# A change to a kernel

A Trainium2 kernel in raw Bass. Each change is traced through the code before it is run; then its result is given, and at the end why.

## The inputs

From the reference program:

~~~python
kernel_name = 'mk_decoder_preln_d1_seqx_r4_586e8d'
~~~

The reference program's inputs, by name, type and shape:

~~~text
x: float32 [4, 512, 256]
ctx_1024: float32 [4, 512, 256]
mask_BxS2_bk1: bool [4, 512]
L0_attn_W_Q: float32 [16, 64, 256]
L0_attn_W_K: float32 [16, 64, 256]
L0_attn_W_V: float32 [16, 64, 256]
L0_attn_W_O: float32 [16, 256, 64]
L0_xattn_Wq: float32 [256, 256]
L0_xattn_bq: float32 [256]
L0_xattn_Wk: float32 [256, 256]
L0_xattn_bk: float32 [256]
L0_xattn_Wv: float32 [256, 256]
L0_xattn_bv: float32 [256]
L0_xattn_Wo: float32 [256, 256]
L0_xattn_bo: float32 [256]
L0_ffn_wqkv: float32 [2, 256, 1536]
L0_ffn_q_scale: float32 [2, 64]
L0_ffn_k_scale: float32 [2, 64]
L0_ffn_wo: float32 [2, 512, 256]
L0_ffn_ln_g: float32 [2, 256]
L0_ffn_ln_b: float32 [2, 256]
L0_ffn_w1: float32 [2, 256, 1364]
L0_ffn_b1: float32 [2, 1364]
L0_ffn_w2: float32 [2, 682, 256]
L0_ffn_b2: float32 [2, 256]
~~~

## The kernel

This version passes the check below. Parts that the changes do not touch are left out, as marked.

~~~python
from contextlib import ExitStack
import numpy as np
import concourse.bass as bass
from concourse import mybir
F32 = mybir.dt.float32
F32R = mybir.dt.float32r
U8 = mybir.dt.uint8
ALU = mybir.AluOpType
# ... lines 9 to 14 stand in the diff
AH, ADH = 16, 64
PAIRS = AH // 2
QUADS = PAIRS // 2
QUNITS = 2 * B
XH, XDH = 16, 16
DEPTH, FH, FDH = 2, 8, 64
INNER = FH * FDH
FPAIRS = FH // 2
HID = int(D * 4 * 2 / 3)
NF = 6
FHALF = P // 2
FROWS = (124, 124, 124, 124, 122, FHALF)
FAT = [sum(FROWS[:f]) for f in range(NF + 1)]
assert FAT[NF] == HID
W_SIZE = (E2 * INNER,) * 3 + (E2 * 2 * HID, NF * D, FPAIRS * D)
W_AT = [sum(W_SIZE[:i]) for i in range(len(W_SIZE) + 1)]
W_PARTS = 11
FIRST_PART = 4
W_PART = W_AT[-1] // W_PARTS
assert W_PART * W_PARTS == W_AT[-1]
W = 128
QK_SCALE = 8.0
NEG = -1e30
LN_EPS = 1e-5
# ... lines 39 to 52 stand in the diff
RUN_FIRST = 24
RUN_SECOND = 18
WINDOWS = {"Sa": (0, 1), "Sb": (2, 3)}
def loc_at(w):
    return 0 if w == 0 else P + LOC * (w - 1)
def constants():
    ident = np.eye(P, dtype=np.float32)
    i = np.arange(P)[:, None]
    j = np.arange(P)[None, :]
    causal = np.zeros((P, S), np.float32)
    causal[:, S - P:] = np.where(j <= i, 0.0, NEG)
    local = np.concatenate([np.where(i <= j, 0.0, NEG), np.where(j <= i, 0.0, NEG)], 1).astype(np.float32)
    heads = (i // XDH == j // XDH).astype(np.float32)
    half = np.arange(0, FDH, 2, dtype=np.float32)
    inv_freq = (1.0 / np.float32(10000.0) ** (half / np.float32(FDH))).astype(np.float32)
# ... lines 68 to 70 left out
    base = ((half + np.float32(0.4 * FDH)) / np.float32(1.4 * FDH)).astype(np.float32)
# ... lines 72 to 78 left out
    shift = np.zeros((P, 2, P), np.float32)
    shift[:, 0, :] = i == j - 1
    shift[P - 1, 1, 0] = 1.0
    return {"c_ident": ident, "c_causal": causal, "c_local": local, "c_heads": heads, "c_shift": shift,
            "c_rot": np.ascontiguousarray(rot)}
def build(nc, a, out, x2_dram, w_dram, tab_dram):
    with ExitStack() as ctx:
        def sem(name):
            return ctx.enter_context(nc.semaphore(name))
        def sbt(stack, name, shape, dt=F32):
            return stack.enter_context(nc.sbuf_tensor(name, shape, dt))
        psum = [ctx.enter_context(nc.psum_tensor(f"psum{i}", [P, 512], F32)) for i in range(8)]
        full = [sem(f"full{i}") for i in range(8)]
        read = [sem(f"read{i}") for i in range(8)]
        ident = sbt(ctx, "ident", [P, P])
# ... lines 94 to 133 left out
        kvs = sbt(r2, "kvs", [P, 2, E2, P])
# ... lines 135 to 149 left out
        r1 = ExitStack()
        aw = sbt(r1, "aw", [P, 3, E2, 2 * P])
# ... lines 152 to 157 left out
        probs = sbt(r1, "probs", [P, 2, 2, TRI_AT[T]])
        pT = sbt(r1, "pT", [P, 2, TRI_AT[T]])
# ... lines 160 to 164 left out
        r1 = ExitStack()
        ctxT = sbt(r1, "ctxT", [P, 2, E2, S])
        kv = sbt(r1, "kv", [P, 2, T, 2 * D])
        xn = sbt(r1, "xn", [P, 2, T, D])
# ... lines 169 to 177 left out
        wo = sbt(ctx, "wo", [P, FPAIRS, D])
# ... lines 179 to 209 left out
        tab = sbt(ctx, "tab", [P, 4, T, FDH])
# ... lines 211 to 233 left out
        s_exp, s_prob = sem("s_exp"), sem("s_prob")
# ... lines 235 to 259 left out
        x2_ld = [sem(f"x2_ld{b}") for b in range(B)]
        fin_done, out_st = sem("fin_done"), sem("out_st")
        NU = PAIRS * B
        count = [0] * 8
        plan = {}
        def take(key, bank):
            plan[key] = (bank, count[bank])
            count[bank] += 1
        STEPS = DEPTH * B
        SET1 = 3
        UNITS = STEPS * FPAIRS
# ... lines 271 to 321 stand in the diff
                   "Sb2@1 Tqk0@2")
        STEP_DVE = ("Tqk3 Tb2@-1 Sa0 fb3@-1 q0@1 w20@-2 Sb0 k0@1 Ta3@-1 q1@1 w21@-2 Tb3@-1 fa0 Sa1 k1@1 Sb1 "
                    "wo0@-1 fb0 wo1@-1 fa1 stats@-1 Ta0 norm@-1 Tb0 Sa2 apply@-1 Tqk0@1 fb1 Sb2 hnT@-1 q2@1 "
                    "Ta1 k2@1 Tb1 Sa3 Tqk1@1 hid0@-1 Sb3 hs0@-1 hid1@-1 hid2@-1 hs1@-1 q3@1 hs2@-1 fa2 "
                    "hid3@-1 k3@1 hs3@-1 hid4@-1 Tqk2@1 hid5@-1 hs4@-1 hs5@-1 fb2 Ta2 fa3 hT@2")
        STEP_ACT = ("Tqk0@1 AV0 q2@1 v1@1 hnT@-1 ea2 k2@1 Ta1 v2@1 eb2 Tb1 hid0@-1 hs0@-1 hid1@-1 Tqk1@1 "
                    "hid2@-1 hs1@-1 hs2@-1 q3@1 hid3@-1 k3@1 Tqk2@1 hs3@-1 hid4@-1 hid5@-1 hs4@-1 hs5@-1 Ta2 "
                    "ea3 hT@2 eb3 Tqk3@1 AV1 q0@2 Tb2 v3@1 k0@2 q1@2 Ta3 AV2 ea0@1 Tb3 k1@2 eb0@1 AV3 Ta0@1 "
                    "ea1@1 Tb0@1 v0@2 eb1@1")
        STEP_POOL = ("k3@1 fb2 fa3 fb3 q0@2 fa0@1 k0@2 fb0@1 fa1@1 norm fb1@1 q1@2 k1@2 q2@2 k2@2 q3@2 fa2@1")
        CLOSE_PE = ("T.29.0 hnT.6 Sa.31 T.29.1 w1.6.0 w1.6.1 Sb.31 AV.29 T.30.0 w1.6.2 T.30.1 w1.6.3 w1.6.4 "
                    "AV.30 T.31.0 wo_early.7.0 T.31.1 w1.6.5 AV.31 wo_early.7.1 wo.7.0 wo.7.1 sh.7 w2.6.0 "
                    "hnT.7 w2.6.1 w1.7.0 w1.7.1 w1.7.2 w1.7.3 w1.7.4 w1.7.5 w2.7.0 w2.7.1")
        CLOSE_DVE = ("soft.27.1 Tqk.7.3 w2.5.0 T.26.1 Sa.28 T.27.0 Sb.28 T.27.1 soft.28.0 Sa.29 Sb.29 w2.5.1 "
                     "soft.28.1 soft.29.0 T.28.0 wo.6.0 wo.6.1 stats.6 norm.6 T.28.1 Sa.30 apply.6 T.29.0 "
                     "soft.29.1 Sb.30 hnT.6 soft.30.0 Sa.31 w1.6.0 T.29.1 w1.6.1 Sb.31 soft.30.1 T.30.0 "
                     "soft.31.0 T.30.1 w1.6.2 w1.6.3 soft.31.1 T.31.0 w1.6.4 T.31.1 hs.6.0 hs.6.1 hs.6.2 "
                     "hs.6.3 w1.6.5 hs.6.4 wo.7.0 wo.7.1 hs.6.5 stats.7 norm.7 apply.7 hnT.7 w2.6.0 w2.6.1 "
                     "w1.7.0 w1.7.1 hs.7.0 w1.7.2 hs.7.1 w1.7.3 w1.7.4 hs.7.2 hs.7.3 w1.7.5 hs.7.4 hs.7.5 "
                     "w2.7.0 w2.7.1")
        CLOSE_ACT = ("AV.28 T.29.0 hnT.6 T.29.1 exp.30.0 w1.6.0 w1.6.1 exp.30.1 AV.29 T.30.0 exp.31.0 w1.6.2 "
                     "w1.6.3 T.30.1 exp.31.1 AV.30 T.31.0 hs.6.0 w1.6.4 hs.6.1 T.31.1 w1.6.5 hs.6.2 hs.6.3 "
                     "AV.31 hs.6.4 hs.6.5 hnT.7 w1.7.0 hs.7.0 w1.7.1 w1.7.2 w1.7.3 hs.7.1 w1.7.4 hs.7.2 "
                     "hs.7.3 w1.7.5 hs.7.4 hs.7.5")
        CLOSE_POOL = ("sum.0 soft.30.1 soft.31.0 soft.31.1 last.6 norm.7 last.7 sum.1")
        MLP = ("stats", "sh", "norm", "apply", "hnT", "hT")
# ... lines 348 to 368 left out
        def unit_items(cycle, u):
            items = []
            for token in cycle.split():
# ... lines 372 to 384 left out
                if what == "part" and 0 <= n - FIRST_PART < DEPTH * W_PARTS:
                    items.append((what, n - FIRST_PART))
                if what == "aw" and j == QUNITS - 1 and c < QUADS - 1:
# ... lines 388 to 402 left out
        pe_order = order_of(START_PE, UNIT_PE, ENTRY_PE, STEP_PE, CLOSE_PE)
        dve_order = order_of(START_DVE, UNIT_DVE, ENTRY_DVE, STEP_DVE, CLOSE_DVE)
        act_order = order_of(START_ACT, UNIT_ACT, ENTRY_ACT, STEP_ACT, CLOSE_ACT)
        pool_order = order_of(START_POOL, UNIT_POOL, ENTRY_POOL, STEP_POOL, CLOSE_POOL)
        norm_no = {key: i for i, key in enumerate(k for k in dve_order if k[0] in ("xn", "norm2", "y"))}
        assert [k[1:] for k in dve_order if k[0] in ("xs", "awo", "xw")] == [k[1:] for k in norm_no]
# ... lines 409 to 411 left out
        def turn(key, which):
            take(key, banks[which][turns[which] % len(banks[which])])
            turns[which] += 1
        for what, *at in pe_order:
            if what == "xT":
                for e in range(E2):
                    turn((what, at[0], e), "e")
            if what in ("pk", "pq", "pv"):
                turn((what, at[0]), "p")
            if what in S_PARTS:
                for k in S_PARTS[what]:
# ... lines 423 to 431 stand in the diff
            if what == "kv":
                for t in range(T):
                    turn(("kv", at[0], t), "c")
            if what == "KV":
                turn((what, *at), "x")
            if what in ("xq", "xo", "xw"):
                for e in range(2):
                    turn((what, at[0], e), "x")
            if what in ("x1T", "hT", "hnT"):
                for e in range(E2):
                    turn((what, at[0], e), "t")
            if what == "qkv":
                turn((at[2], at[0], at[1]), "g")
            if what == "wo" and at[0] < STEPS - 1 or what in ("wo_early", "w2"):
                turn((what.split("_")[0], *at), "g")
            if what == "w1":
                turn(("w1g", *at), "g")
                if at[1] < NF - 1:
                    turn(("w1a", *at), "g")
                else:
                    plan["w1a", at[0], at[1]] = plan["w1g", at[0], at[1]]
            if what == "sh":
                turn(("sh", *at), "g")
            if what == "Tqk":
                turn(("Tq", *at), "t")
                turn(("Tk", *at), "t")
            if what == "T":
                turn(("T", *at, 0), "t")
                turn(("T", *at, 1), "t")
            if what == "AV":
                turn(("O", at[0]), "g")
# ... lines 463 to 468 stand in the diff
                pe.wait_ge(read[bank], n)
            return psum[bank]
        def wait_full(eng, use):
            bank, n = use
            eng.wait_ge(full[bank], n + 1)
            return psum[bank]
        def wait_read(eng, use):
            bank, n = use
            eng.wait_ge(read[bank], n + 1)
        def wait_early(eng):
            wait_full(eng, plan["KV", B - 1])
            wait_full(eng, plan["x1T", B - 1, 1])
# ... lines 481 to 484 left out
        def _(sp):
            def quad_weights(c):
                sp.dma_start(aw[:, :, :, :], a["w_quads"][c]).then_inc(ld_aw, 16)
# ... lines 488 to 490 left out
            sp.dma_start(ident[:, :], a["c_ident"]).then_inc(ld_const, 16)
# ... lines 492 to 497 left out
            for t, src in ((xwq, "xwq"), (xwkv, "xwkv"), (xwo, "xwo")):
                sp.dma_start(t[:, :, :], a[src].rearrange("(k p) e -> p k e", p=P)).then_inc(ld_xw, 16)
# ... lines 500 to 518 left out
            def layer_wo(l):
                sp.dma_start(flat(wo[:, :, :]), a["w_all"][l, :, W_AT[5]:W_AT[6]]).then_inc(ld_lwo, 16)
            def layer_tab(l):
                sp.dma_start(tab[:, :, :, :].rearrange("p a t d -> p (a t d)"), tab_dram[l]).then_inc(ld_tab, 16)
# ... lines 523 to 552 left out
            wait_full(sp, plan["pv", NU - 1])
# ... lines 554 to 559 left out
            for b in range(B):
                if b >= 2:
                    wait_full(sp, plan["kv", b - 2, T - 1])
# ... lines 563 to 567 left out
            wait_full(sp, plan["awo", B - 1, 1])
            for c in range(3):
                layer_wqkv_hi(0, c)
            wait_read(sp, plan["kv", B - 1, T - 1])
            layer_tab(0)
            sp.dma_start(local[:, :], a["c_local"]).then_inc(ld_local, 16)
            for b in range(B):
                wait_read(sp, plan["xw", b, 0])
                wait_read(sp, plan["xw", b, 1])
# ... lines 577 to 599 left out
            for tp in range(2):
                wait_read(sp, plan["wo", B - 1, tp])
# ... lines 602 to 611 left out
            for b in range(B):
                dst = out[b].rearrange("(t p) e -> p t e", p=P)
                if b < B - 2:
                    sp.wait_ge(fin_done, b + 1)
                    sp.dma_start(dst, y[:, b, :, :]).then_inc(out_st, 16)
                else:
                    for tp in range(2):
                        wait_read(sp, plan["w2", STEPS - B + b, tp])
                        rows = slice(2 * tp, 2 * tp + 2)
                        sp.dma_start(dst[:, rows], y[:, b, rows, :]).then_inc(out_st, 16)
            sp.wait_ge(out_st, 16 * (B + 2))
        @block.gpsimd
        def _(pool):
# ... lines 625 to 633 left out
            def probabilities(u, h):
# ... lines 635 to 638 left out
                ins.then_inc(s_prob, 1)
# ... lines 640 to 643 left out
            def add_output_bias(b):
                if b == 0:
                    pool.wait_ge(ld_xw, 16 * 8)
                pool.wait_ge(ln_done, norm_no["norm2", b] + 1)
# ... lines 648 to 683 left out
            def ones_for_bias():
                wait_full(pool, plan["xw", B - 1, 1])
# ... lines 686 to 704 left out
            for what, *at in pool_order:
# ... lines 706 to 727 left out
                if what == "norm":
# ... lines 729 to 731 left out
                if what == "sum":
                    final_sum(*at)
        @block.scalar
        def _(act):
            def copy(dst, src):
                return act.activation(dst, src, ACT.Copy)
            def round_weights_of_quad(c, i):
                act.wait_ge(ld_aw, 16 * c + 16)
                copy(aw_hi[:, i], aw[:, i]).then_inc(a_hi, 1)
            def round_norm(b):
                for e in range(E2):
                    bank = wait_full(act, plan["xT", b, e])
                    copy(xnT_hi[:, b, e, :], bank[:, :]).then_inc(x_hi, 1)
            def round_q(u):
                bank = wait_full(act, plan["pq", u])
                copy(qh[:, :], bank[:, :]).then_inc(q_hi, 1)
            def round_k(u):
                bank = wait_full(act, plan["pk", u])
                copy(kh[:, :], bank[:, :]).then_inc(k_hi, 1)
            def evac_v(u):
                bank = wait_full(act, plan["pv", u])
                b, i = divmod(u % QUNITS, 2)
                copy(v[:, b % 2, 2 * i:2 * i + 2, :], bank[:, :].rearrange("p (t c) -> p t c", c=2 * P))\
                    .then_inc(read[plan["pv", u][0]], 1)
            def exponentials(u, h):
                act.wait_ge(s_neg, 2 * u + (h + 1))
                for i in range(T):
                    pr = probs[:, u % 2, h, TRI_AT[i]:TRI_AT[i + 1]]
                    ins = act.activation(pr, pr, ACT.Exp, bias=negmax[:, u % 2, h, i:i + 1], scale=ADH ** -0.5,
# ... lines 761 to 772 stand in the diff
                    copy(xnT[:, e, b, :], bank[:, :]).then_inc(read[plan["x1T", b, e][0]], 1)
            def keys(b):
                act.wait_ge(k_min, b + 1)
                act.activation(ktmp[:, :, :], ktmp[:, :, :], ACT.Exp).then_inc(k_exp, 1)
                act.wait_ge(k_fin, b + 1)
                act.activation(ktmp[:, :, :], kf[:, b % 2, :, :], ACT.Square).then_inc(k_sq, 1)
                act.wait_ge(k_ss, b + 1)
                act.activation(knorm[:, b % 2, :, :], knorm[:, b % 2, :, :], ACT.Sqrt).then_inc(k_sqrt, 1)
            def queries(s):
                for e in range(E2):
                    bank = wait_full(act, plan["xq", s, e])
                    act.activation(qr[:, e, :], bank[:, :], ACT.Relu, bias=xbq[:, e:e + 1]).then_inc(q_relu, 1)
                for e in range(E2):
                    wait_read(act, plan["xq", s, e])
# ... lines 787 to 792 left out
            def evac_xo(b):
                for e in range(E2):
                    use = plan["xo", b, e]
                    bank = wait_full(act, use)
                    copy(oxT[:, b % 2, e, :], bank[:, :]).then_inc(read[use[0]], 1)
            def round_part(i):
# ... lines 799 to 801 left out
                copy(w_half[:, i % 2, :], w_raw[:, i % 2, :]).then_inc(part_hi, 1)
            def evac_hT(m):
                for e in range(E2):
                    bank = wait_full(act, plan["hT", m, e])
                    copy(hT_hi[:, e, e:S + e], bank[:, :]).then_inc(h_hi, 1)
            def qkv_tile(m, t, what):
                use = plan[what, m, t]
                bank = wait_full(act, use)
                if what == "v":
                    copy(lv[:, m % 2, t, :], bank[:, :]).then_inc(read[use[0]], 1)
# ... lines 812 to 816 left out
            def evac_tq(m, t):
                use = plan["Tq", m, t]
                src = wait_full(act, use)[:, :].rearrange("p (j s) -> p j s", s=P)
                dst = lqT[:, t] if m % 2 else lqT[:, :, t]
                copy(dst, src).then_inc(read[use[0]], 1)
# ... lines 822 to 830 left out
            def evac_T(u, h):
                use = plan["T", u, h, 0]
                bank = wait_full(act, use)
                copy(lpT[:, h, 0:S], bank[:, :]).then_inc(read[use[0]], 1)
            def evac_O(u):
                use = plan["O", u]
                bank = wait_full(act, use)
                copy(loT[:, FPAIRS - 1 - u % FPAIRS, :], bank[:, :]).then_inc(read[use[0]], 1)
# ... lines 839 to 850 left out
            def gates(m, f):
# ... lines 852 to 855 left out
                rows = FROWS[f]
                bias = b1[0:rows, m // B, 1, f:f + 1]
                if f < NF - 1:
                    act.activation(gl[0:rows, f % GELU_T, :], bank[0:rows, :], ACT.Gelu, bias=bias)\
                        .then_inc(read[use[0]], 1)
# ... lines 861 to 863 left out
            def round_hidden(m, f):
                rows = FROWS[f]
# ... lines 866 to 870 left out
                copy(hid_hi[0:rows, f, :], hid[0:rows, f, :]).then_inc(hd_hi, 1)
# ... lines 872 to 921 left out
        def _(dve):
            def norm_stats(n, src):
                for t in range(T):
                    dve.bn_stats(stats[:, n % 2, t, 0:6], src[:, t, :]).then_inc(ln_stats, 1)
# ... lines 926 to 928 left out
            def norm_apply(n, src, dst):
                dve.wait_ge(ln_mv, T * (n + 1))
                dve.wait_ge(ln_rstd, n + 1)
                for t in range(T):
                    ins = dve.tensor_scalar(dst[:, t, :], src[:, t, :], mv[:, n % 2, t, 0:1], rstd[:, n % 2, t:t + 1],
                                            ALU.subtract, ALU.mult)
                ins.then_inc(ln_done, 1)
            def rest_of_norm(b):
                for e in range(E2):
                    use = plan["xT", b, e]
                    bank = wait_full(dve, use)
                    dve.wait_ge(x_hi, E2 * b + e + 1)
                    dve.tensor_tensor(xnT_lo[:, b, e, :], bank[:, :], xnT_hi[:, b, e, :], ALU.subtract)\
                        .then_inc(read[use[0]], 1)
            def rest_of_weights_of_quad(c, i):
                dve.wait_ge(a_hi, 3 * c + (i + 1))
                dve.tensor_tensor(aw_lo[:, i], aw[:, i], aw_hi[:, i], ALU.subtract).then_inc(a_lo, 1)
            def rest_of_q(u):
                use = plan["pq", u]
                bank = wait_full(dve, use)
                dve.wait_ge(q_hi, u + 1)
                dve.tensor_tensor(ql[:, :], bank[:, :], qh[:, :], ALU.subtract).then_inc(read[use[0]], 1)
            def rest_of_k(u):
                use = plan["pk", u]
                bank = wait_full(dve, use)
                if u == 0:
                    dve.wait_ge(k_zero, 1)
                dve.wait_ge(k_hi, u + 1)
                dve.tensor_tensor(kl[:, :], bank[:, :], kh[:, :], ALU.subtract).then_inc(read[use[0]], 1)
            def masked_scores(u, part):
                if u == 0 and part == "sA":
                    dve.wait_ge(ld_causal, 16)
                for k in S_PARTS[part]:
                    for h in range(2):
                        bank = wait_full(dve, plan["s", u, h, k])
                        at = 0
                        for i in S_TILES[k]:
                            ins = dve.tensor_tensor_reduce(
                                probs[:, u % 2, h, TRI_AT[i]:TRI_AT[i + 1]], bank[:, at:at + TRI[i]],
                                causal[:, S - TRI[i]:S], 1.0, -3e38, ALU.add, ALU.max, rowmax[:, u % 2, h, i:i + 1])
                            at += TRI[i]
                        ins.then_inc(read[plan["s", u, h, k][0]], 1)
                if part == "sA":
                    return
                for h in range(2):
                    for k in range(3):
                        wait_read(dve, plan["s", u, h, k])
                    dve.tensor_scalar(negmax[:, u % 2, h, :], rowmax[:, u % 2, h, :], -ADH ** -0.5, None, ALU.mult)\
                        .then_inc(s_neg, 1)
            def inverse_sums(u, h):
# ... lines 979 to 990 stand in the diff
                bank = wait_full(dve, use)
                dve.tensor_copy(zT[:, b, pair, :], bank[:, :]).then_inc(read[use[0]], 1)
            def stats_of_x(b):
                dve.wait_ge(ld_x[b], 16)
                norm_stats(norm_no["xn", b], x[:, b])
            def normalize_x(b):
                if b >= 2:
                    wait_full(dve, plan["xT", b - 2, 0])
                    wait_full(dve, plan["xT", b - 2, 1])
                norm_apply(norm_no["xn", b], x[:, b], xn1[:, b % 2])
            def kept_keys():
                dve.wait_ge(ld_xw, 16 * 8)
                dve.tensor_scalar(xkeep[:, :, :], xmask[:, :, :], -1.0, 1.0, ALU.mult, ALU.add).then_inc(k_keep, 1)
            def add_attention(b):
                dve.wait_ge(ld_x[b], 32)
                for tp in range(2):
                    use = plan["awo", b, tp]
                    bank = wait_full(dve, use)
                    xs = x[:, b, 2 * tp:2 * tp + 2, :]
                    dve.tensor_tensor(xs, bank[:, :].rearrange("p (t e) -> p t e", e=D), xs, ALU.add)\
                        .then_inc(read[use[0]], 1)
            def norm2_stats(b):
                wait_read(dve, plan["awo", b, 0])
                wait_read(dve, plan["awo", b, 1])
                norm_stats(norm_no["norm2", b], x[:, b])
            def norm2_apply(b):
                if b >= 2:
                    wait_full(dve, plan["x1T", b - 2, 0])
                    wait_full(dve, plan["x1T", b - 2, 1])
                norm_apply(norm_no["norm2", b], x[:, b], xn[:, b % 2])
            def add_kv_bias(b):
                for t in range(T):
                    use = plan["kv", b, t]
                    bank = wait_full(dve, use)
                    dve.tensor_tensor(kv[:, b % 2, t, :], bank[:, :], xbkv[:, :], ALU.add).then_inc(read[use[0]], 1)
                for t in range(T):
                    wait_read(dve, plan["kv", b, t])
                dve.tensor_scalar(ktmp[:, :, :], kv[:, b % 2, :, 0:D], 0.0, None, ALU.min).then_inc(k_min, 1)
            def keys(b):
# ... lines 1030 to 1033 left out
                norm = knorm[:, b % 2, :, :]
# ... lines 1035 to 1038 left out
                dve.tensor_scalar(norm, norm, NORM_EPS, None, ALU.max).then_inc(k_rec, 1)
                dve.wait_ge(k_rec, 3 * b + 1)
                dve.reciprocal(norm, norm).then_inc(k_rec, 1)
# ... lines 1042 to 1044 left out
                dve.tensor_tensor(norm, norm, keep, ALU.mult).then_inc(k_rec, 1)
# ... lines 1046 to 1050 left out
            def mask_kv(b):
# ... lines 1052 to 1055 left out
                ins.then_inc(read[use[0]], 1)
            def queries(s):
                for e in range(E2):
# ... lines 1059 to 1061 left out
                    dve.tensor_scalar(qm[:, e, :], bank[:, :], xbq[:, e:e + 1], 0.0, ALU.add, ALU.min)\
                        .then_inc(read[use[0]], 1)
# ... lines 1064 to 1067 left out
            def scale_kv(s):
# ... lines 1069 to 1071 left out
                wait_read(dve, plan["KV", s])
# ... lines 1073 to 1075 left out
            def add_cross(b):
                dve.wait_ge(bo_done, b + 1)
                for tp in range(2):
                    use = plan["xw", b, tp]
                    bank = wait_full(dve, use)
                    xs = x[:, b, 2 * tp:2 * tp + 2, :]
                    dve.tensor_tensor(xs, bank[:, :].rearrange("p (t e) -> p t e", e=D), xs, ALU.add)\
                        .then_inc(read[use[0]], 1)
                for tp in range(2):
                    wait_read(dve, plan["xw", b, tp])
                norm_stats(norm_no["y", b], x[:, b])
            def tables(l):
                H = FDH // 2
                dst = (tab_first, rot)[l]
# ... lines 1090 to 1098 left out
            def evac_hT(m):
                for e in range(E2):
# ... lines 1101 to 1103 left out
                    dve.tensor_tensor(hT_lo[:, e, e:S + e], bank[:, :], hT_hi[:, e, e:S + e], ALU.subtract)\
                        .then_inc(read[use[0]], 1)
            def qkv_tile(m, t, what):
# ... lines 1107 to 1114 left out
                src = bank[:, :].rearrange("p (h d) -> p h d", d=FDH)
# ... lines 1116 to 1122 left out
                dve.tensor_tensor(rb[:, i, :].rearrange("p (h a d) -> p h a d", a=2, d=FDH // 2), swapped, sin,
                                  ALU.mult).then_inc(read[use[0]], 1)
# ... lines 1125 to 1132 left out
            def evac_tk(m, t):
                use = plan["Tk", m, t]
                bank = wait_full(dve, use)
                dst = lkT[:, t] if m % 2 else lkT[:, :, t]
                dve.tensor_copy(dst, bank[:, :].rearrange("p (j s) -> p j s", s=P)).then_inc(read[use[0]], 1)
# ... lines 1138 to 1142 left out
            def local_scores(u, part):
                m, j = divmod(u, FPAIRS)
                for h in range(2):
# ... lines 1146 to 1148 left out
                    for w in WINDOWS[part]:
                        lo, hi = loc_at(w), loc_at(w + 1)
# ... lines 1151 to 1154 left out
                    ins.then_inc(read[use[0]], 1)
# ... lines 1156 to 1159 left out
                for h in range(2):
                    for part in WINDOWS:
                        wait_read(dve, plan["S", u, h, part])
# ... lines 1163 to 1167 left out
            def evac_T(u, h):
                use = plan["T", u, h, 1]
                bank = wait_full(dve, use)
                dve.tensor_copy(lpT[:, h, S:LOC_N], bank[:, 0:LOC_N - S]).then_inc(read[use[0]], 1)
            def add_to_y(what, m, tp):
# ... lines 1173 to 1175 left out
                dve.tensor_tensor(ys, bank[:, :].rearrange("p (t e) -> p t e", e=D), ys, ALU.add)\
                    .then_inc(read[use[0]], 1)
            def mlp_stats(m):
                for tp in range(2):
                    wait_read(dve, plan["wo", m, tp])
                for t in range(T):
                    dve.bn_stats(stats[:, 0, t, 0:6], y[:, m % B, t, 0:P]).then_inc(f_stats, 1)
            def mlp_norm(m):
                bank = wait_full(dve, plan["sh", m])
# ... lines 1185 to 1189 left out
            def mlp_apply(m):
# ... lines 1191 to 1198 left out
                ins.then_inc(read[use[0]], 1)
# ... lines 1200 to 1203 left out
            def hidden(m, f):
                use = plan["w1a", m, f]
                rows = FROWS[f]
# ... lines 1207 to 1216 left out
                dve.scalar_tensor_tensor(hid[0:rows, f, :], bank[at, :], b1[at, m // B, 0, f:f + 1],
                                         gl[at, f % GELU_T, :], ALU.add, ALU.mult).then_inc(read[use[0]], 1)
            def rest_of_hidden(m, f):
                rows = FROWS[f]
# ... lines 1221 to 1307 left out
        def _(pe):
# ... lines 1309 to 1316 left out
            def transposed_x(b):
# ... lines 1318 to 1321 left out
                pe.wait_ge(ln_done, norm_no["xn", b] + 1)
                for e in range(E2):
# ... lines 1324 to 1327 left out
                    ins.then_inc(full[use[0]], 1)
                if b == 0:
                    keep_running(RUN_SECOND)
            def project_qk(u, i):
                c, j, b, pair = unit_at(u)
                if c == 0:
                    for e in range(E2):
                        wait_read(pe, plan["xT", b, e])
                pe.wait_ge(a_lo, 3 * c + (i + 1))
                use = plan[("pk", "pq")[i], u]
                bank = wait_free(pe, use)
                cols = slice(j % 2 * P, (j % 2 + 1) * P)
                product(bank[:, :], [(w[:, i, e, cols], x[:, b, e, :]) for e in range(E2)
                                     for w, x in ((aw_hi, xnT_lo), (aw_lo, xnT_hi), (aw_hi, xnT_hi))])\
                    .then_inc(full[use[0]], 1)
            def project_v(u):
                c, j, b, pair = unit_at(u)
                pe.wait_ge(a_lo, 3 * c + 3)
                use = plan["pv", u]
# ... lines 1347 to 1352 left out
                ins.then_inc(full[use[0]], 1)
            def scores(u, part):
                if part == "sA":
                    wait_read(pe, plan["pq", u])
                    wait_read(pe, plan["pk", u])
                for k in S_PARTS[part]:
                    banks_of = [wait_free(pe, plan["s", u, h, k]) for h in range(2)]
                    at = 0
                    for i in S_TILES[k]:
                        n = max(TRI[i], LOC)
                        cols = slice(i * P, (i + 1) * P)
                        for term, (kt, qt) in enumerate(((kl, qh), (kh, ql), (kh, qh))):
                            for h in range(2):
                                rows = slice(h * ADH, (h + 1) * ADH)
                                ins = mm(banks_of[h][:, at:at + n], kt[rows, cols], qt[rows, 0:n], start=term == 0,
                                         stop=term == 2)
# ... lines 1369 to 1387 stand in the diff
                q, j, b, pair = unit_at(u)
                i = j % 2
                if i == 0:
                    wait_read(pe, plan["pv", u + 1])
                use = plan["z", u]
                bank = wait_free(pe, use)
                for c in range(T):
                    for h in range(2):
                        rows = slice(h * ADH, (h + 1) * ADH)
                        cols = slice(i * P + h * ADH, i * P + (h + 1) * ADH)
                        ins = mm(bank[rows, c * P:S], v[:, b % 2, c, cols],
                                 pT[:, h, KEYB_AT[c]:KEYB_AT[c] + KEYB[c]], start=c == 0, stop=c == T - 1)
                ins.then_inc(full[use[0]], 1)
            def attention_output(b):
# ... lines 1402 to 1404 left out
                for tp in range(2):
                    use = plan["awo", b, tp]
# ... lines 1407 to 1411 left out
                    ins.then_inc(full[use[0]], 1)
            def keys_values(b):
# ... lines 1414 to 1416 left out
                for t in range(T):
                    use = plan["kv", b, t]
                    bank = wait_free(pe, use)
                    product(bank[:, :], [(ctxT[:, b % 2, e, t * P:(t + 1) * P], xwkv[:, e, :]) for e in range(E2)])\
                        .then_inc(full[use[0]], 1)
            def norm2_T(b):
                pe.wait_ge(ln_done, norm_no["norm2", b] + 1)
                for e in range(E2):
                    use = plan["x1T", b, e]
# ... lines 1426 to 1428 left out
                    ins.then_inc(full[use[0]], 1)
            def k_t_v(b):
# ... lines 1431 to 1437 left out
                ins.then_inc(full[use[0]], 1)
            def queries(s):
                for e in range(E2):
                    wait_read(pe, plan["x1T", s, e])
                for c in range(E2):
                    use = plan["xq", s, c]
                    bank = wait_free(pe, use)
                    product(bank[:, :], [(xwq[:, e, c * P:(c + 1) * P], xnT[:, e, s, :]) for e in range(E2)])\
                        .then_inc(full[use[0]], 1)
            def cross_values(b):
                pe.wait_ge(kvs_done, 2 * (b + 1))
                for e in range(E2):
                    use = plan["xo", b, e]
                    bank = wait_free(pe, use)
                    product(bank[:, :], [(kvs[:, b % 2, e, :], qT[:, b % 2, e, :])]).then_inc(full[use[0]], 1)
            def cross_output(b):
                for e in range(E2):
                    wait_read(pe, plan["xo", b, e])
                for tp in range(2):
# ... lines 1457 to 1462 left out
                    ins.then_inc(full[use[0]], 1)
            def transposed_y(m):
# ... lines 1465 to 1470 left out
                for e in range(E2):
# ... lines 1472 to 1475 left out
                    ins.then_inc(full[use[0]], 1)
            def qkv_tile(m, t, what):
                l = m // B
                if t == 0:
                    if what == "q":
                        for e in range(E2):
                            wait_read(pe, plan["hT", m, e])
# ... lines 1483 to 1487 left out
                rows = slice(t * P, (t + 1) * P)
                product(bank[:, :], [(h[:, e, rows], w[:, c, e, :]) for e in range(E2)
                                     for h, w in ((hT_lo, wqkv_hi), (hT_hi, wqkv_lo), (hT_hi, wqkv_hi))])\
                    .then_inc(full[use[0]], 1)
            def transposed_qk(m, t):
                for i, (what, done) in enumerate((("Tq", l_q), ("Tk", l_k))):
# ... lines 1494 to 1498 left out
                    ins.then_inc(full[use[0]], 1)
            def local_scores(u, part):
# ... lines 1501 to 1504 left out
                pair = [wait_free(pe, plan["S", u, h, part]) for h in range(2)]
                at = 0
                for w in WINDOWS[part]:
                    c, d = q_at(m, j, w)
                    lo = max(w - 1, 0)
                    n = (w + 1 - lo) * P
                    keys = lkT[:, lo:w + 1, j, :] if m % 2 else lkT[:, j, lo:w + 1, :]
                    for h in range(2):
                        rows = slice(h * FDH, (h + 1) * FDH)
                        ins = mm(pair[h][:, at:at + n].rearrange("p (w k) -> p w k", k=P), lqT[rows, c, d, :],
                                 keys[rows], start=True, stop=True)
                        if w == WINDOWS[part][-1]:
                            ins.then_inc(full[plan["S", u, h, part][0]], 1)
                    at += n
            def local_transposes(u, h):
                pe.wait_ge(l_prob, 2 * u + h + 1)
                for k in range(2):
# ... lines 1522 to 1524 left out
                    for c in (2 * k, 2 * k + 1):
                        for w in range(c, min(c + 2, T)):
                            lo = loc_at(w) + (P if w == c and w else 0)
                            ins = pe.transpose(bank[:, at:at + P], lp[:, u % 2, h, lo:lo + P], ident[:, :])
                            at += P
                    ins.then_inc(full[use[0]], 1)
            def local_values(u):
# ... lines 1532 to 1538 left out
                for c in range(T):
                    n = LOC if c < T - 1 else P
                    for h in range(2):
                        rows = slice(h * FDH, (h + 1) * FDH)
# ... lines 1543 to 1545 left out
                ins.then_inc(full[use[0]], 1)
            def output_part(m, tp, pairs=range(FPAIRS)):
# ... lines 1548 to 1557 left out
                if FPAIRS - 1 in pairs:
                    ins.then_inc(full[use[0]], 1)
            def shifted_half(m):
                if m == 0:
                    pe.wait_ge(ld_shift, 16)
                for tp in range(2):
                    wait_read(pe, plan["wo", m, tp])
# ... lines 1565 to 1568 left out
                mm(bank[:, P:T * P].rearrange("p (t e) -> p t e", e=P), shift[:, 1, :], y[:, m % B, 0:T - 1, P:D],
                   start=False, stop=True, skip_group_check=True).then_inc(full[use[0]], 1)
            def transposed_norm(m):
                pe.wait_ge(f_hn, m + 1)
                for e in range(E2):
# ... lines 1574 to 1577 left out
                    ins.then_inc(full[use[0]], 1)
            def hidden_part(m, f):
# ... lines 1580 to 1583 left out
                for what in ("w1g", "w1a") if f < NF - 1 else ("w1g",):
                    rows = FROWS[f] if f < NF - 1 else P
                    lo = 2 * FAT[f] + (rows if what == "w1a" else 0)
                    use = plan[what, m, f]
                    bank = wait_free(pe, use)
                    product(bank[0:rows, :], [(w[:, e, lo:lo + rows], h[:, e, :]) for e in range(E2)
                                              for w, h in ((w1_hi, hnT_lo), (w1_lo, hnT_hi), (w1_hi, hnT_hi))])\
                        .then_inc(full[use[0]], 1)
            def krows(f):
                return FROWS[f] if f < NF - 1 else P
            def second_part(m, tp):
# ... lines 1595 to 1604 left out
                ins.then_inc(full[use[0]], 1)
# ... lines 1606 to 1656 left out
def kernel(x, ctx_1024, mask_BxS2_bk1, L0_attn_W_Q, L0_attn_W_K, L0_attn_W_V, L0_attn_W_O, L0_xattn_Wq, L0_xattn_bq,
# ... lines 1658 to 1665 left out
    def hidden_rows(w):
        parts = np.asarray(w).reshape(DEPTH, 2, HID)
        rows = np.zeros((DEPTH, P, 2, NF), parts.dtype)
# ... lines 1669 to 1682 left out
    def by_partitions(wqkv, w1, w2, wo):
        def rows(w):
# ... lines 1685 to 1716 left out
~~~

## The check

Each version is built for the chip and then run in the instruction-level simulator with its race detector on. The run must end, and the outputs must be finite and agree with the reference within bounds. A version can fail by a data race, a semaphore race, a deadlock, NaN or inf, wrong values, a read of memory that it has not written, or a refusal by the build. The simulator fills memory that was never written with NaN and refuses most reads of bytes that still belong to an earlier tile. The race detector takes semaphore waits and drains, with what follows from them, as order. Queue order serves between TensorE's matmuls and transposes, except in the row-tile case below; on another engine it does not order a compute instruction's write after an earlier compute instruction's read, whatever the distance. It also counts as data races, when nothing orders them, two engines on one PSUM bank and 32-partition quadrant, reads included; two matmuls from different row tiles of one tiling mode into one bank and quadrant; and two Pool instructions in which different Q7 cores both read or both write the same 16 partitions, the cores being counted from each operand's start partition. A wait on an engine's compute instruction covers its earlier compute instructions. Most reads of SBUF or PSUM bytes last written under another tensor's name are refused, padding included.

## Change 1, to the kernel above

~~~diff
--- before.py
+++ after.py
@@ -9,6 +9,7 @@
 ACT = mybir.ActivationFunctionType
 AX = mybir.AxisListType
 P = 128
+HP = P // 2
 B, S, D = 4, 512, 256
 T = S // P
 E2 = D // P
@@ -39,14 +40,13 @@
 NORM_EPS = 1e-12
 TRI = [P * (i + 1) for i in range(T)]
 S_TILES = ((3,), (2,), (1, 0))
-S_PARTS = {"sA": (0, 1), "sB": (2,)}
-S_BANKS = ((0, 1), (2, 3), (0, 1))
-T_BANKS = (4, 5, 2, 3, 4, 5)
-Z_BANK = 4
+S_PARTS = {"sA": (0,), "sB": (1, 2)}
+S_BANKS = ((0, 1), (2, 3), (4, 5))
+T_BANKS = ((4, 5), (2, 3), (4, 5))
 TRI_AT = [sum(TRI[:i]) for i in range(T + 1)]
 KEYB = [S - P * j for j in range(T)]
 KEYB_AT = [0, 512, 1024, 896]
-T_TILES = ((0,), (1, 3), (2,))
+T_BLOCKS = (((0, 0), (0, 1), (0, 3)), ((1, 0), (1, 1), (1, 3)), ((0, 2), (1, 2)))
 LOC = 2 * P
 LOC_N = P + LOC * (T - 1)
 GELU_T = 2
@@ -271,51 +271,47 @@
         def unit_at(u):
             c, j = divmod(u, QUNITS)
             return c, j, j // 2, 2 * c + j % 2
-        START_PE = ("xT.0 pk.0 xT.1 pq.0 pv.0 sA.0 sB.0 pk.1 pq.1 pv.1 sA.1 xT.2 sB.1 pk.2 pq.2 t.0.0 t.0.2 "
-                    "t.0.1 t.0.3 t.0.4 t.0.5 pv.2 sA.2 z.0 pq.3 sB.2 xT.3 pk.3 t.1.0 t.1.1 t.1.2 t.1.3 t.1.4 "
-                    "t.1.5")
-        START_DVE = ("xs.0 xn.0 xs.1 xT.0 aw.0.0 xn.1 aw.0.1 aw.0.2 pk.0 pq.0 xT.1 sA.0 sB.0 xs.2 pk.1 pq.1 "
-                     "xn.2 r.0.0 sA.1 r.0.1 sB.1 xT.2 pk.2 t.0.0 xs.3 pq.2 t.0.2 t.0.4 xn.3 r.1.0 sA.2 r.1.1 "
-                     "z.0 sB.2 xT.3 t.1.0 pk.3 pq.3 t.1.2 t.1.4")
-        START_ACT = ("aw.0.0 aw.0.1 xT.0 aw.0.2 pk.0 pq.0 xT.1 pv.0 e.0.0 pk.1 pq.1 pv.1 e.0.1 xT.2 pk.2 pq.2 "
-                     "t.0.1 t.0.3 t.0.5 pv.2 e.1.0 e.1.1 xT.3 pk.3 pq.3 t.1.1 t.1.3 t.1.5")
+        START_PE = ("xT.0 pk.0 xT.1 pq.0 pv.0 sA.0 sB.0 pk.1 pq.1 pv.1 sA.1 sB.1 xT.2 pk.2 pq.2 t.0.0 t.0.1 "
+                    "sA.2 t.0.2 sB.2 z.0 pv.2 xT.3 pk.3 pq.3")
+        START_DVE = ("xs.0 xn.0 xT.0 aw.0.0 aw.0.1 aw.0.2 xs.1 xn.1 pk.0 xT.1 pq.0 sA.0 sB.0 xs.2 xn.2 pk.1 "
+                     "pq.1 sA.1 r.0.0 r.0.1 sB.1 xs.3 xn.3 xT.2 pk.2 pq.2 t.0.0 t.0.2 t.0.4 sA.2 r.1.0 sB.2 "
+                     "r.1.1 z.0 xT.3 pk.3 pq.3")
+        START_ACT = ("xT.0 aw.0.0 aw.0.1 aw.0.2 pk.0 xT.1 pq.0 pv.0 e.0.0 e.0.1 pk.1 pq.1 pv.1 xT.2 e.1.0 "
+                     "pk.2 pq.2 t.0.1 t.0.3 t.0.5 e.1.1 pv.2 xT.3 pk.3 e.2.0 pq.3")
         START_POOL = ("ln.0 ln.1 ln.2 f.0.0 f.0.1 ln.3 f.1.0 f.1.1")
-        UNIT_PE = ("sA@2 z sB@2 pv@2 pk@3 pq@3 t0@1 t1@1 t2@1 t3@1 t4@1 t5@1")
-        UNIT_DVE = ("sA@2 r0@1 z sB@2 r1@1 aw2@2 pk@3 aw0@3 t0@1 pq@3 aw1@3 t2@1 t4@1")
-        UNIT_ACT = ("e0@1 e1@1 pv@2 aw2@2 pk@3 aw0@3 pq@3 aw1@3 t1@1 t3@1 part@1 t5@1")
+        UNIT_PE = ("t0 t1 sA@2 t2 sB@2 z pv@2 pk@3 pq@3")
+        UNIT_DVE = ("t0 t2 t4 sA@2 r0@1 sB@2 r1@1 z aw2@2 pk@3 aw0@3 pq@3 aw1@3")
+        UNIT_ACT = ("t1 t3 t5 e1@1 pv@2 aw2@2 pk@3 aw0@3 e0@2 pq@3 aw1@3 part@1")
         UNIT_POOL = ("f0@1 f1@1 part@1")
-        ENTRY_PE = ("sA.30 z.28 sB.30 pv.30 pk.31 pq.31 t.29.0 t.29.1 t.29.2 t.29.3 t.29.4 t.29.5 sA.31 z.29 "
-                    "sB.31 pv.31 t.30.0 t.30.1 t.30.2 t.30.3 t.30.4 t.30.5 z.30 awo.0 t.31.0 t.31.1 t.31.3 "
-                    "t.31.2 t.31.5 t.31.4 kv.0 z.31 awo.1 x1T.0 KV.0 xq.0 kv.1 awo.2 x1T.1 xq.1 kv.2 KV.1 "
-                    "x1T.2 xo.0 kv.3 xw.0 awo.3 xq.2 KV.2 xo.1 x1T.3 KV.3 hT.0 xq.3 v.0.0 q.0.0 k.0.0 xw.1 "
-                    "q.0.1 k.0.1 Tqk.0.0 q.0.2 k.0.2 v.0.1 xo.2 q.0.3 v.0.2 Tqk.0.1 k.0.3 v.0.3 hT.1 xw.2 "
-                    "xo.3 Tqk.0.2 q.1.0 k.1.0 xw.3 Tqk.0.3 v.1.0 q.1.1 v.1.1 Sa.0 v.1.2 Sb.0 Tqk.1.0 k.1.1 "
-                    "Sa.1 q.1.2 Sb.1 k.1.2 q.1.3 T.0.0 k.1.3 Tqk.1.1 Sa.2 T.0.1 v.1.3 AV.0 hT.2 Sb.2 T.1.0 "
-                    "T.1.1 Sa.3 Tqk.1.2 q.2.0 Sb.3 AV.1 T.2.0 k.2.0 Tqk.1.3 T.2.1 Sa.4 q.2.1 Sb.4 AV.2 T.3.0 "
-                    "v.2.0 Sa.5 T.3.1 k.2.1 AV.3 Sb.5 wo.0.0 wo.0.1 T.4.0 Sa.6 sh.0 T.4.1 v.2.1 Tqk.2.0 AV.4 "
-                    "Sb.6")
-        ENTRY_DVE = ("sA.30 r.29.0 z.28 sB.30 r.29.1 pk.31 t.29.0 t.29.2 pq.31 t.29.4 sA.31 r.30.0 z.29 sB.31 "
-                     "r.30.1 t.30.0 t.30.2 t.30.4 z.30 tab.0 r.31.0 r.31.1 t.31.0 awo.0 tab.1 t.31.2 t.31.4 "
-                     "kv.0 z.31 norm2.0 keys.0 awo.1 xq.0 KV.0 qadd.0 kv.1 norm2.1 kvs.0 keys.1 awo.2 norm2.2 "
-                     "xq.1 kv.2 KV.1 keys.2 kv.3 qadd.1 xw.0 kvs.1 keys.3 awo.3 y.0 xq.2 norm2.3 qadd.2 KV.2 "
-                     "kvs.2 hT.0 KV.3 xq.3 qadd.3 q.0.0 k.0.0 xw.1 q.0.1 k.0.1 q.0.2 Tqk.0.0 k.0.2 kvs.3 y.1 "
-                     "Tqk.0.1 hT.1 q.0.3 k.0.3 xw.2 q.1.0 Tqk.0.2 k.1.0 Tqk.0.3 xw.3 Sa.0 q.1.1 Sb.0 Sa.1 "
-                     "Tqk.1.0 soft.0.0 k.1.1 Sb.1 T.0.0 soft.0.1 q.1.2 Tqk.1.1 k.1.2 T.0.1 soft.1.0 y.2 "
-                     "soft.1.1 Sa.2 hT.2 Sb.2 T.1.0 q.1.3 T.1.1 Sa.3 soft.2.0 k.1.3 soft.2.1 Sb.3 Tqk.1.2 y.3 "
-                     "T.2.0 soft.3.0")
-        ENTRY_ACT = ("e.29.0 e.29.1 pv.30 pk.31 pq.31 t.29.1 t.29.3 t.29.5 e.30.0 e.30.1 e.31.0 pv.31 t.30.1 "
-                     "t.30.3 t.30.5 e.31.1 t.31.1 t.31.3 t.31.5 keys.0 x1T.0 xq.0 qadd.0 keys.1 x1T.1 xq.1 "
-                     "keys.2 xo.0 qadd.1 x1T.2 keys.3 xq.2 x1T.3 qadd.2 hT.0 xo.1 xq.3 q.0.0 qadd.3 k.0.0 "
-                     "v.0.0 q.0.1 k.0.1 q.0.2 v.0.1 xo.2 k.0.2 Tqk.0.0 v.0.2 Tqk.0.1 hT.1 q.0.3 v.0.3 k.0.3 "
-                     "xo.3 q.1.0 k.1.0 Tqk.0.2 v.1.0 Tqk.0.3 q.1.1 Tqk.1.0 v.1.1 k.1.1 exp.0.0 q.1.2 v.1.2 "
-                     "exp.0.1 T.0.0 k.1.2 exp.1.0 Tqk.1.1 T.0.1 exp.1.1 AV.0 hT.2 v.1.3 q.1.3 T.1.0 k.1.3 "
-                     "exp.2.0 T.1.1 exp.2.1 Tqk.1.2 exp.3.0 T.2.0 AV.1 Tqk.1.3 q.2.0 exp.3.1 T.2.1 k.2.0 AV.2 "
-                     "q.2.1 T.3.0 exp.4.0 T.3.1 exp.4.1 k.2.1 AV.3 v.2.0 exp.5.0 T.4.0 exp.5.1 T.4.1")
-        ENTRY_POOL = ("f.29.0 f.29.1 f.30.0 f.30.1 f.31.0 f.31.1 norm2.0 norm2.1 kvs.0 norm2.2 kvs.1 y.0 "
-                      "norm2.3 zeros.0 kvs.2 q.0.0 k.0.0 q.0.1 y.1 k.0.1 kvs.3 q.0.2 k.0.2 q.0.3 k.0.3 q.1.0 "
-                      "k.1.0 y.2 q.1.1 y.3 soft.0.0 k.1.1 soft.0.1 q.1.2 soft.1.0 soft.1.1 k.1.2 q.1.3 "
-                      "soft.2.0 k.1.3 soft.2.1 soft.3.0 soft.3.1 q.2.0 k.2.0 q.2.1 soft.4.0 soft.4.1 soft.5.0 "
-                      "norm.0 k.2.1 soft.5.1 q.2.2 k.2.2 q.2.3 soft.6.0")
+        ENTRY_PE = ("t.29.0 t.29.1 sA.31 t.29.2 sB.31 z.29 pv.31 t.30.0 t.30.1 t.30.2 z.30 awo.0 t.31.0 "
+                    "t.31.1 t.31.2 z.31 kv.0 awo.1 x1T.0 KV.0 xq.0 kv.1 awo.2 x1T.1 xq.1 kv.2 KV.1 x1T.2 "
+                    "xo.0 kv.3 xw.0 awo.3 xq.2 KV.2 xo.1 x1T.3 KV.3 hT.0 xq.3 v.0.0 q.0.0 k.0.0 xw.1 q.0.1 "
+                    "k.0.1 Tqk.0.0 q.0.2 k.0.2 v.0.1 xo.2 q.0.3 v.0.2 Tqk.0.1 k.0.3 v.0.3 hT.1 xw.2 xo.3 "
+                    "Tqk.0.2 q.1.0 k.1.0 xw.3 Tqk.0.3 v.1.0 q.1.1 v.1.1 Sa.0 v.1.2 Sb.0 Tqk.1.0 k.1.1 Sa.1 "
+                    "q.1.2 Sb.1 k.1.2 q.1.3 T.0.0 k.1.3 Tqk.1.1 Sa.2 T.0.1 v.1.3 AV.0 hT.2 Sb.2 T.1.0 T.1.1 "
+                    "Sa.3 Tqk.1.2 q.2.0 Sb.3 AV.1 T.2.0 k.2.0 Tqk.1.3 T.2.1 Sa.4 q.2.1 Sb.4 AV.2 T.3.0 v.2.0 "
+                    "Sa.5 T.3.1 k.2.1 AV.3 Sb.5 wo.0.0 wo.0.1 T.4.0 Sa.6 sh.0 T.4.1 v.2.1 Tqk.2.0 AV.4 Sb.6")
+        ENTRY_DVE = ("t.29.0 t.29.2 t.29.4 sA.31 r.30.0 sB.31 r.30.1 z.29 t.30.0 t.30.2 t.30.4 z.30 tab.0 "
+                     "r.31.0 r.31.1 awo.0 tab.1 t.31.0 t.31.2 t.31.4 z.31 kv.0 norm2.0 keys.0 awo.1 xq.0 KV.0 "
+                     "qadd.0 kv.1 norm2.1 kvs.0 keys.1 awo.2 norm2.2 xq.1 kv.2 KV.1 keys.2 kv.3 qadd.1 xw.0 "
+                     "kvs.1 keys.3 awo.3 y.0 xq.2 norm2.3 qadd.2 KV.2 kvs.2 hT.0 KV.3 xq.3 qadd.3 q.0.0 k.0.0 "
+                     "xw.1 q.0.1 k.0.1 q.0.2 Tqk.0.0 k.0.2 kvs.3 y.1 Tqk.0.1 hT.1 q.0.3 k.0.3 xw.2 q.1.0 "
+                     "Tqk.0.2 k.1.0 Tqk.0.3 xw.3 Sa.0 q.1.1 Sb.0 Sa.1 Tqk.1.0 soft.0.0 k.1.1 Sb.1 T.0.0 "
+                     "soft.0.1 q.1.2 Tqk.1.1 k.1.2 T.0.1 soft.1.0 y.2 soft.1.1 Sa.2 hT.2 Sb.2 T.1.0 q.1.3 "
+                     "T.1.1 Sa.3 soft.2.0 k.1.3 soft.2.1 Sb.3 Tqk.1.2 y.3 T.2.0 soft.3.0")
+        ENTRY_ACT = ("t.29.1 t.29.3 t.29.5 e.30.1 pv.31 e.31.0 t.30.1 t.30.3 t.30.5 e.31.1 t.31.1 t.31.3 "
+                     "t.31.5 keys.0 x1T.0 xq.0 qadd.0 keys.1 x1T.1 xq.1 keys.2 xo.0 qadd.1 x1T.2 keys.3 xq.2 "
+                     "x1T.3 qadd.2 hT.0 xo.1 xq.3 q.0.0 qadd.3 k.0.0 v.0.0 q.0.1 k.0.1 q.0.2 v.0.1 xo.2 k.0.2 "
+                     "Tqk.0.0 v.0.2 Tqk.0.1 hT.1 q.0.3 v.0.3 k.0.3 xo.3 q.1.0 k.1.0 Tqk.0.2 v.1.0 Tqk.0.3 "
+                     "q.1.1 Tqk.1.0 v.1.1 k.1.1 exp.0.0 q.1.2 v.1.2 exp.0.1 T.0.0 k.1.2 exp.1.0 Tqk.1.1 T.0.1 "
+                     "exp.1.1 AV.0 hT.2 v.1.3 q.1.3 T.1.0 k.1.3 exp.2.0 T.1.1 exp.2.1 Tqk.1.2 exp.3.0 T.2.0 "
+                     "AV.1 Tqk.1.3 q.2.0 exp.3.1 T.2.1 k.2.0 AV.2 q.2.1 T.3.0 exp.4.0 T.3.1 exp.4.1 k.2.1 "
+                     "AV.3 v.2.0 exp.5.0 T.4.0 exp.5.1 T.4.1")
+        ENTRY_POOL = ("f.30.0 f.30.1 f.31.0 f.31.1 norm2.0 norm2.1 kvs.0 norm2.2 kvs.1 y.0 norm2.3 zeros.0 "
+                      "kvs.2 q.0.0 k.0.0 q.0.1 y.1 k.0.1 kvs.3 q.0.2 k.0.2 q.0.3 k.0.3 q.1.0 k.1.0 y.2 q.1.1 "
+                      "y.3 soft.0.0 k.1.1 soft.0.1 q.1.2 soft.1.0 soft.1.1 k.1.2 q.1.3 soft.2.0 k.1.3 soft.2.1 "
+                      "soft.3.0 soft.3.1 q.2.0 k.2.0 q.2.1 soft.4.0 soft.4.1 soft.5.0 norm.0 k.2.1 soft.5.1 "
+                      "q.2.2 k.2.2 q.2.3 soft.6.0")
         STEP_PE = ("q2@1 hnT@-1 v2@1 k2@1 Ta1 Sa3 hid0@-1 Tb1 hid1@-1 Tqk1@1 Sb3 hid2@-1 q3@1 hid3@-1 k3@1 "
                    "Tqk2@1 hid4@-1 hid5@-1 AV1 Ta2 v3@1 hT@2 w20@-1 Tqk3@1 q0@2 Tb2 Sa0@1 AV2 Sb0@1 k0@2 "
                    "Ta3 q1@2 w21@-1 Tb3 k1@2 Sa1@1 AV3 Sb1@1 Ta0@1 wo0 wo1 v0@2 sh Tb0@1 v1@2 Sa2@1 AV0@1 "
@@ -423,9 +419,10 @@
                     for h in range(2):
                         take(("s", at[0], h, k), S_BANKS[k][h])
             if what == "t":
-                take((what, *at), T_BANKS[at[1]])
+                for half in range(2):
+                    take((what, at[0], 2 * at[1] + half), T_BANKS[at[1]][half])
             if what == "z":
-                take((what, *at), Z_BANK)
+                turn((what, *at), "p")
             if what == "awo":
                 for tp in range(2):
                     turn(("awo", at[0], tp), "a")
@@ -463,6 +460,13 @@
             if what in ("Sa", "Sb"):
                 take(("S", at[0], 0, what), 0)
                 take(("S", at[0], 1, what), 1)
+        def transposed(bank, n):
+            g, half = divmod(n, 2)
+            if g < 2:
+                dst = pT[:, g, 0:KEYB_AT[2]].rearrange("p (b s q) -> p b s q", s=2, q=HP)[:, :, half, :]
+                return bank[:, :].rearrange("p (b q) -> p b q", q=HP), dst
+            dst = pT[:, :, KEYB_AT[2]:TRI_AT[T]].rearrange("p h (b s q) -> p h b s q", s=2, q=HP)[:, :, :, half, :]
+            return bank[:, 0:2 * LOC // 2].rearrange("p (h b q) -> p h b q", h=2, q=HP), dst
         def wait_free(pe, use):
             bank, n = use
             if n:
@@ -761,12 +765,9 @@
                                          accum_out=den[:, u % 2, h, i:i + 1])
                 ins.then_inc(s_exp, 1)
             def evac_pT(u, n):
-                h, k = divmod(n, 3)
                 use = plan["t", u, n]
-                bank = wait_full(act, use)
-                at = KEYB_AT[T_TILES[k][0]]
-                w = sum(KEYB[j] for j in T_TILES[k])
-                copy(pT[:, h, at:at + w], bank[:, 0:w]).then_inc(read[use[0]], 1)
+                src, dst = transposed(wait_full(act, use), n)
+                copy(dst, src).then_inc(read[use[0]], 1)
             def evac_x1T(b):
                 for e in range(E2):
                     bank = wait_full(act, plan["x1T", b, e])
@@ -979,12 +980,9 @@
                 dve.wait_ge(s_exp, 2 * u + (h + 1))
                 dve.reciprocal(rden[:, u % 2, h, :], den[:, u % 2, h, :]).then_inc(s_rden, 1)
             def evac_pT(u, n):
-                h, k = divmod(n, 3)
                 use = plan["t", u, n]
-                bank = wait_full(dve, use)
-                at = KEYB_AT[T_TILES[k][0]]
-                w = sum(KEYB[j] for j in T_TILES[k])
-                dve.tensor_copy(pT[:, h, at:at + w], bank[:, 0:w]).then_inc(read[use[0]], 1)
+                src, dst = transposed(wait_full(dve, use), n)
+                dve.tensor_copy(dst, src).then_inc(read[use[0]], 1)
             def evac_z(u):
                 c, j, b, pair = unit_at(u)
                 use = plan["z", u]
@@ -1369,19 +1367,19 @@
                                 if term == 2 and i == S_TILES[k][-1]:
                                     ins.then_inc(full[plan["s", u, h, k][0]], 1)
                         at += TRI[i]
-            def transposes(u, n):
-                h, k = divmod(n, 3)
-                if k == 0:
-                    pe.wait_ge(s_prob, 2 * u + (h + 1))
-                use = plan["t", u, n]
-                bank = wait_free(pe, use)
-                at = 0
-                for c in T_TILES[k]:
-                    for i in range(c, T):
-                        lo = TRI_AT[i] + c * P
-                        ins = pe.transpose(bank[:, at:at + P], probs[:, u % 2, h, lo:lo + P], ident[:, :])
-                        at += P
-                ins.then_inc(full[use[0]], 1)
+            def transposes(u, g):
+                pe.wait_ge(s_prob, 2 * u + (1 if g == 0 else 2))
+                uses = [plan["t", u, 2 * g + half] for half in range(2)]
+                banks_of = [wait_free(pe, use) for use in uses]
+                blocks = [(h, i, c) for h, c in T_BLOCKS[g] for i in range(c, T)]
+                for n, (h, i, c) in enumerate(blocks):
+                    lo = TRI_AT[i] + c * P
+                    for half in range(2):
+                        rows = slice(half * HP, (half + 1) * HP)
+                        ins = pe.transpose(banks_of[half][:, n * HP:(n + 1) * HP], probs[rows, u % 2, h, lo:lo + P],
+                                           ident[rows, rows])
+                        if n == len(blocks) - 1:
+                            ins.then_inc(full[uses[half][0]], 1)
             def weighted_values(u):
                 for n in range(2 * 3):
                     wait_read(pe, plan["t", u, n])
~~~

### Trace

1. Hunks in the diff's order.
- `HP = 64` is added.
- `S_PARTS` becomes sA=(0), sB=(1,2). `S_BANKS[2]` moves from banks 0,1 to 4,5. `T_BANKS` becomes pairs per group. `Z_BANK` goes.
- `T_BLOCKS` replaces `T_TILES`, giving three groups.
- The START/UNIT/ENTRY orders of all four engines change.
- Planning: each `t` takes two uses (n=2g+half), and `z` turns in set "p".
- `transposed()` is new: a PSUM source view and a strided pT view.
- `evac_pT` on ACT and DVE uses it.
- PE `transposes(u, g)` issues 64-row transposes, with half 0 and half 1 in different banks.

2. Sizes. TRI_AT = 0,128,384,768,1280.
- Group 0 blocks: c=0 has 4, c=1 has 3, c=3 has 1, making 8. 8·64 = 512 columns, one full bank.
- Group 1 is the same for h=1.
- Group 2 has c=2, i=2,3 for two heads: 4 blocks, 256 columns, and `2 * LOC // 2` = 256.

3. Does the destination view place blocks rightly? For g<2, pT 0:1024 splits into b=8, s=2, q=64. The block order c0 (0..511), c1 (512..895), c3 (896..1023) matches `KEYB_AT`. For g=2, 1024:1280 per head gives b=2, s=2, q=64. Half `half` holds query rows half·64+q, so the column is b·128+half·64+q. The values agree with what `weighted_values` reads.

4. Operands: `probs[rows, ...]` is [64,128], `ident[rows, rows]` is a 64×64 identity on the same partitions, and the output is [128,64]. K=64 row slices at 0 and 64 are the shape that `scores` already uses. fp32 in and out, PSUM read by DVE and ACT only. Nothing here breaks a hardware rule.

5. Do the two row tiles meet in one bank? Half 0 goes to 4, 2, 4 and half 1 to 5, 3, 5. The Trainium skill's PSUM page says different row tiles must not write one bank at the same time. Group 2 reuses 4 and 5 with the same halves, after `wait_free`. Scores k=2 put h=0 (rows 0-63) in 4 and h=1 in 5, again after `wait_free`. Separate at every use.

6. Single-buffered pT: does evacuation of t(u) overwrite what z(u-1) reads? The PE runs `t0 t1 ... t2 ... z` in unit u, after z(u-1). The full increment of t(u) covers z(u-1). In ENTRY, z.29 precedes t.30 and z.30 precedes t.31. Ordered.

7. Single-buffered qh/kh: pk@3 and pq@3 follow sB@2 on the PE, so their full waits cover the score reads. In START, pk.3 follows sB.2. Ordered.

8. Deadlock for u=0. PE: t.0.0 t.0.1 sA.2 t.0.2 sB.2 z.0. t.0.1 needs s_prob ≥ 2, from Pool `f.0.1`, after r.0.1 on DVE, which precedes t.0.0 there. t.0.2 needs banks 4,5 read: DVE t.0.0 and ACT t.0.1 come first. sA.2 takes banks 0,1, freed by sA.1. sB.2 needs 4,5 freed by t.0.4 (DVE) and t.0.5 (ACT), both scheduled earlier. e.1.1 on ACT follows t.0.5 and needs sB.1, already done. z.0 needs all six reads. No cycle. In unit u, ACT e0@2 needs s_neg from DVE sB@2, whose inputs do not need ACT beyond t5. It closes too.

9. probs is double-buffered by u%2, so scores of u+2 overwrite the slot that t(u) reads. The old PE order had all t(u) in the unit before sA(u+2), so the wait on full of sA(u+2) covered every transpose of u. The new PE order is `t0 t1 sA@2 t2 sB@2`: sA(u+2) is issued before t2(u). What does t2 still read? Blocks (h, i, c) = (0,2,2), (0,3,2), (1,2,2), (1,3,2). The i=3 ones start at `lo` = 768+256 = 1024, so columns 1024:1152. sA(u+2) has k=0, tile i=3, and DVE writes probs[:, u%2, h, 768:1280]. The bytes overlap.

10. Is DVE's write ordered after those reads by something else? The DVE order is `t0 t2 t4 sA@2`. t4 is n=4: group 2, half 0, bank 4. `wait_full` on it waits for the increment attached at n==3, half=0. The inner loop then issues half=1 for the same block, incrementing full of bank 5. Issue order for u=0, group 2: (0,2,2) h0/h1 halves, (0,3,2) both, (1,2,2) both, (1,3,2) half 0 [inc bank 4], (1,3,2) half 1 [inc bank 5]. The bank 4 wait covers the first seven, not the eighth.

11. Who waits for the eighth? The bank 5 full is waited on by n=5, which is `t.0.5` on ACT. DVE next runs `masked_scores(2, "sA")`: its waits are full of ("s",2,0,0) in bank 0 and ("s",2,1,0) in bank 1, both incremented by PE instructions issued before t.0.2. No wait on full[5] or read[5] stands between. `evac_pT` on DVE waits on its own use only.

12. So the pair is: the PE transpose reading probs[64:128, 0, 1, 1024:1152] and the DVE `tensor_tensor_reduce` writing probs[:, 0, 1, 768:1280] for u=2. DVE's h=0 write is safe, since its last reader (0,3,2) half 1 is issued earlier than the bank 4 increment. The h=1 write is not. The evacuation and the h=0 reduce give a time margin, yet no semaphore carries the order.

13. A middle trip, u=10: UNIT_DVE `t0 t2 t4 sA@2` and UNIT_PE `t1 sA@2 t2` give the same pair with slot 0. ENTRY u=29, with `t.29.4 sA.31`, has it in slot 1. It recurs in all units that have a u+2.

14. sB(u+2) is issued after t2(u) on the PE, so its full waits cover the eighth transpose; i=2,1,0 rows are safe. ACT's exponentials follow ACT's own t5 and s_neg. z's banks in set "p" are in left-out lines; `wait_free` applies to them. The DVE dispatch loop is also left out and unchanged; it had no need of an extra wait before sA.

15. Weighing: layout, banks, values and progress hold. The uncovered read of probs by the last half-1 transpose against DVE's sA(u+2) write is present on every schedule as a missing order, first at u=0. The forecast is that the race detector reports it.

Verdict before the run: it fails with a data race (chance of passing: 12 in 100).

### Result

The version failed with a data race.

~~~text
RaceCondition: Single-core race (core 0)
WRITE(probs) without proper synchronization with prior op READ(probs) which is PE instruction #220, but this WRITE is only synchronized with PE instructions through #219.
Prior Instruction I-7595 :  PE Matmult out=[dt.float32@psum5_set+192:[[512, 128], [1, 64]]] in=[dt.float32@ident_set+8256:[[128, 64], [1, 64]], dt.float32@probs_set+329984:[[5120, 64], [1, 128]]] start_tensor_calc=True stop_tensor_calc=True is_transpose=True tile_size=(64, 128) tile_position=(64, 0)  update:S[full5]++1
Current Instruction I-3611 : DVE TENSOR_TENSOR_REDUCE_ADD_MAX wait:S[full1]>=3 out=[dt.float32@probs_set+2048:[[5120, 128], [1, 512]], dt.float32@rowmax_set+7:[[16, 128], [1, 1]]] in=[dt.float32@psum1_set:[[512, 128], [1, 512]], dt.float32@causal_set:[[512, 128], [1, 512]], -300000000000000000000000000000000000000, 1] isa_opcode=174 verify=True op_name=TENSOR_TENSOR_REDUCE_ADD_MAX rd1_en=True subdim=0 shape=CustomDveShape.TTSS imm2=0.0 row=1 perf_max=0 stateful=False 
~~~

## Trying a fix

Steps 10 to 12 found it: PE #220, I-7595, reads `probs` and increments `full5`; DVE I-3611 overwrites it after waiting only for `full1` at 3, covering PE through #219. Before `sA` of `u`, DVE needs `full` of `("t", u - 2, 5)`; waiting there keeps the new orders.

~~~diff
--- before.py
+++ after.py
@@ -960,4 +960,6 @@
                 if u == 0 and part == "sA":
                     dve.wait_ge(ld_causal, 16)
+                if u >= 2 and part == "sA":
+                    wait_full(dve, plan["t", u - 2, 5])
                 for k in S_PARTS[part]:
                     for h in range(2):
~~~

The increment of `full5` sits on the last transpose of the unit, so the wait covers every read of the `probs` slot, in START, UNIT and ENTRY alike. That transpose needs only evacuations which precede `sA` on DVE and ACT, so no cycle arises. Later increments come from PE after the counted one. The remaining risk is a second fault hidden by the first, likely in bank turns or reused storage in left-out lines; it weighs less than the closed order. Chance of passing: 83 in 100.

The patched version passed the check.

The run confirms the missing order and shows that nothing it hid fails the check; it was not made on a chip. The patch cures the fault, giving up only the overlap of DVE's `sA` write with the last transpose. `sB` needs no such wait, since its scores follow `t2` on the PE. "needs only evacuations" is false: `transposes` also waits for `s_prob`, which Pool raises. The words that DVE waits only for `full1` at 3, "covering PE through #219", are false too: that increment sits on a score matmul of `sA.2`, issued before `t.0.2`, and DVE's order through #219 comes from its earlier wait for `full4` in the evacuation `t.0.4`.

## Why change 1 failed

The deciding rule is the check's, as the message applies it: a wait on a compute instruction's increment covers that instruction and earlier compute instructions of its engine, and nothing later. Before the change every transpose of a unit was issued ahead of the score matmuls that refill its slot, so the wait for those scores covered the reads.

Harm on a chip is unclear. The Trainium skill's TensorE page measures matmuls of different row groups starting about 4 ns apart, and DVE has an evacuation and a reduce to run first, but no semaphore guarantees it.

The trace in hindsight. The forecast before the first run was right. Steps 9 to 12 decided it, and they hold.

One false step: step 1 says "START/UNIT/ENTRY orders of all four engines change"; `START_POOL` and `UNIT_POOL` are unchanged, and on Pool only `ENTRY_POOL` changes.

Step 14 left the banks of z in set "p" to unprinted lines. The pass of the patched version settles that doubt for the check, along with progress and values. Recurrence at u=10 and u=29 (step 13) follows from the orders, but the failing run stopped at its first pair.

To carry over. When a transpose group is split over two banks whose evacuations go to different engines, and a later producer's matmuls are moved ahead of that group, check that the waits of the engine overwriting the transposed source cover the last-issued transpose that reads those bytes, whichever bank it writes. A wait on that transpose covers the earlier ones too.
